# A change to a kernel

A Trainium2 kernel in raw Bass. Each change is traced through the code before it is run; then its result is given, and at the end why.

## The inputs

From the reference program:

~~~python
kernel_name = 'mk_decoder_preln_d1_seqx_r2_3ebc81'
~~~

The reference program's inputs, by name, type and shape:

~~~text
x: float32 [4, 2048, 512]
ctx_1024: float32 [4, 77, 512]
L0_attn_log_dt: float32 [64]
L0_attn_log_Lambda_real: float32 [64]
L0_attn_Lambda_imag: float32 [64]
L0_attn_V: complex64 [64, 64]
L0_attn_Vinv: complex64 [64, 64]
L0_xattn_Wq: float32 [512, 512]
L0_xattn_Wk: float32 [512, 512]
L0_xattn_Wv: float32 [512, 512]
L0_xattn_Wo: float32 [512, 512]
L0_ffn_W_exp: float32 [512, 2048]
L0_ffn_b_exp: float32 [2048]
L0_ffn_up_weights: float32 [11, 1024, 2, 2]
L0_ffn_up_bias: float32 [2048]
L0_ffn_down_weights: float32 [11, 1024, 2, 2]
L0_ffn_W_con: float32 [2048, 512]
L0_ffn_b_con: float32 [512]
L0_ffn_down_bias: float32 [512]
~~~

## The kernel

This version passes the check below. Parts that the changes do not touch are left out, as marked.

~~~python
import concourse.bass as bass
from concourse import mybir
from contextlib import ExitStack
import math
def decoder_layer(nc, x, ctxT, log_dt, log_re, lam_im, vt, vinv, wqT, wkT, wvT, woT, wexpT, bexp, upbias,
                  lo_up, lo_dn, hi_up, hi_dn, wcon, bcon, dbias, ident_in, out):
    F32, F32R, I32 = mybir.dt.float32, mybir.dt.float32r, mybir.dt.int32
    ALU = mybir.AluOpType
    ACT = mybir.ActivationFunctionType
    AX = mybir.AxisListType
    P = 128
    NB, S, D = x.shape
# ... lines 13 to 16 left out
    HD = D // NH
    KC = D // P
    HPC = P // HD
    CK = HPC * L
# ... lines 21 to 25 left out
    VW = [2 * HD, HPC * HD, HPC * HD]
    V_AT = [0, VW[0], VW[0] + VW[1], sum(VW)]
# ... lines 28 to 35 left out
    T = GT // P
    NG = NB * S // GT
# ... lines 38 to 78 left out
    ident = keep.put("ident", [P, P], F32)
# ... lines 80 to 178 left out
    X = r3.put("X", [P, 2 * T, D], F32)
# ... lines 180 to 190 left out
    xth, xtl = [t for _, t in sorted(xth, key=lambda v: v[0])], [t for _, t in sorted(xtl, key=lambda v: v[0])]
    U = nc.alloc_sbuf_tensor_at("U", [P, 4, GT], F32, offset=after_keep + 4 * T * D)
    before = spots[-1] + 8 * GT
# ... lines 194 to 209 left out
    G = [[nc.alloc_sbuf_tensor_at(f"G{q}_{c}", [P, GT], F32, offset=places[4 * c + q]) for c in range(HC)] for q in range(4)]
# ... lines 211 to 214 left out
    with ExitStack() as ctx:
        def sem(name):
            return ctx.enter_context(nc.semaphore(name))
        ps = ctx.enter_context(nc.psum_tensor("ps", [P, 8, 512], F32))
# ... lines 219 to 233 left out
        half_ready, xn1_ready = sem("half_ready"), sem("xn1_ready")
        t1_done, hi1_done, lo1_done = sem("t1_done"), sem("hi1_done"), sem("lo1_done")
        s5_done, x1_ready = sem("s5_done"), sem("x1_ready")
        up_mul, up_add = sem("up_mul"), sem("up_add")
        dn_q, dn_a, dn_b = sem("dn_q"), sem("dn_a"), sem("dn_b")
        dn_p = [sem("dn_p_act"), sem("dn_p_pool")]
        fold_pe = sem("fold_pe")
        fold_out = [sem("fold_out_act"), sem("fold_out_dve")]
        fold_stored = [sem(f"fold_stored{i}") for i in range(4)]
        upb_ready = sem("upb_ready")
        x1_loaded, x2_stored = sem("x1_loaded"), sem("x2_stored")
        wq_loaded, wq_hi, wq_lo = sem("wq_loaded"), sem("wq_hi"), sem("wq_lo")
        wo_loaded, wo_hi, wo_lo = sem("wo_loaded"), sem("wo_hi"), sem("wo_lo")
        k_zero, v_zero, k_loaded, v_loaded = sem("k_zero"), sem("v_zero"), sem("k_loaded"), sem("v_loaded")
        p_zero = sem("p_zero")
        xn2_ready = sem("xn2_ready")
        pre_pe, pre_hi, pre_lo = sem("pre_pe"), sem("pre_hi"), sem("pre_lo")
        pe_slot, act_hi, dve_slot = sem("pe_slot"), sem("act_hi"), sem("dve_slot")
        s_done, top_ready, max_step, e_ready = sem("s_done"), sem("top_ready"), sem("max_step"), sem("e_ready")
        exp_ps, exp_done = sem("exp_ps"), sem("exp_done")
        sum_step, rinv_ready, p_ready = sem("sum_step"), sem("rinv_ready"), sem("p_ready")
        wc_loaded, wc_step, wc_ready = sem("wc_loaded"), sem("wc_step"), sem("wc_ready")
        wc_hi, wc_lo, wc_stored = sem("wc_hi"), sem("wc_lo"), sem("wc_stored")
        ob_loaded, ob_ready, out_stored = sem("ob_loaded"), sem("ob_ready"), sem("out_stored")
        x2_loaded = [sem(f"x2_loaded{i}") for i in range(2)]
        w_loaded = [sem(f"w_loaded{i}") for i in range(RING)]
        xn3_ready, x3_pe, x3_raw, x3_mix = sem("xn3_ready"), sem("x3_pe"), sem("x3_raw"), sem("x3_mix")
        x3_hi, x3_lo = sem("x3_hi"), sem("x3_lo")
        unit_done, first_copied, up_sum, gelu_done = sem("unit_done"), sem("first_copied"), sem("up_sum"), sem("gelu_done")
        mix_done, t1_mixed, t4_half, t4_mixed = sem("mix_done"), sem("t1_mixed"), sem("t4_half"), sem("t4_mixed")
        g_hi, g_lo = sem("g_hi"), sem("g_lo")
        xr_loaded, xr_ready, dn_sum, x_added, x_last = sem("xr_loaded"), sem("xr_ready"), sem("dn_sum"), sem("x_added"), sem("x_last")
        x_pre, last_half = sem("x_pre"), sem("last_half")
        LN_STEPS = 4
        HB = 2
        P_SLOT = {2: 0, 3: 4, 0: 14, 1: 21}
        O_SLOT = {2: 3, 3: 7, 0: 18, 1: 20}
        X_SLOT = (9, 11, 17, 19)
        V_SLOT = (8, 10, 12, 13)
        Q_SLOT = 24
        FIRST_X, FIRST_Q = (8, 9, 10, 11), (17, 24, 25, 27)
        x_slot = lambda g, c: X_SLOT[c] if g else FIRST_X[c]
        q_slot = lambda g, o: Q_SLOT + o if g else FIRST_Q[o]
        FIRST_SLOTS = FIRST_X + FIRST_Q + tuple(P_SLOT[t] + q for t in range(2) for q in range(3))
        SLOT_GROUP = [-1] * 3 + [-2] + [-1] * 3 + [-2] + [-1, 1, -1, 1, -1, -1] + [0] * 3 + [1, -1, 1, -1] + [0] * 3 + [1] * 4
        SLOTS, HI_SLOTS = 28, 24
        hi_slot = lambda n: n - sum(o < n for o in O_SLOT.values())
        A11, S2, A12, S3, S1, A22, S4 = range(PROD)
        B11, T2, B21, T3, T1, T4, B22 = range(PROD)
        Q11, Q12, Q21, Q22 = range(4)
        SPLIT_ORDER = (B11, T3, T2, B21, B22, T4, T1)
        FIRST_ORDER = (B11, B21, T3, T2, T1, T4, B22)
        MIX_BEFORE = {B11: 0, B21: 0, B22: 0, T3: 1, T2: 2, T4: 3, T1: 4}
        X_SOURCE = {B11: 0, T2: 0, T1: 0, T3: 1, T4: 1, B21: 2, B22: 3}
        UP_BANK = {A11: 0, S2: 1, S3: 2, A12: 0, S1: 3, A22: 2, S4: 3}
        DN_BANK = {A11: 0, S2: 2, S3: 4, A12: 0, S1: 2, A22: 4, S4: 2}
        UP_SUMS = SUM_U2, SUM_U3, SUM_22, SUM_21, SUM_12 = range(5)
        GELU_11, GELU_22, GELU_21, GELU_12 = range(4)
        DN_SUMS = DN_U2, DN_U3, DN_11, DN_22, DN_21, DN_12 = range(6)
        TURN_AT = 12
        FIRST_TURN = 0, 1, 4, 5, 2, 3, 6, 7
        X_MIX_AT = 24, 28, 32, 37
        X_HI_AT = 25, 27, 30, 33, 35, 38, 40
        X_LO_AT = 26, 30, 34, 39, 42, 46, 48
        DN_AT = 29, 35, 40, 44, 51, 55
        unit = lambda p, n: 2 * UNITS * p + n + 1
        up_unit = lambda p, c, j: unit(p, PROD * c + j)
        dn_unit = lambda p, e: unit(p, UNITS + e)
        summed = lambda p, c, i: 5 * HC * p + 5 * c + i + 1
        gelued = lambda p, c, i: 4 * HC * p + 4 * c + i + 1
        dn_summed = lambda p, i: 6 * p + i + 1
        copied = lambda p, c: (HC + 1) * p + c + 1
        mixed = lambda p, c, o: 2 * HC * p + 2 * c + (1 if o == T3 else 2)
        split = lambda p, e: UNITS * p + e + 1
        x_split = lambda p, o: PROD * p + (SPLIT_ORDER if p else FIRST_ORDER).index(o) + 1
        def after(eng, s, n):
            if not (isinstance(n, int) and n == 0):
                eng.wait_ge(s, n)
        class Link:
            def __init__(self, eng, s, n=0):
                self.eng, self.s, self.n = eng, s, n
            def __call__(self, ins, meanwhile=None):
                self.n = self.n + 1
                ins.then_inc(self.s, 1)
                if meanwhile:
                    meanwhile()
                self.eng.wait_ge(self.s, self.n)
        class Slots:
# ... lines 322 to 325 left out
            def done(self, ins, n):
                ins.then_inc(self.s, n - self.last)
                self.last = n
# ... lines 329 to 333 left out
        for h in range(HPC):
# ... lines 335 to 340 left out
        assert [(h, c) for h, _, _, c, _ in pieces] == [(0, 0), (1, 0), (1, 1), (2, 1), (3, 1), (3, 2), (3, 2)]
        def split3(pe, bank, parts, first=True, last=True, go_on=False):
            n = 3 * len(parts)
            i = 0
            for ah, al, bh, bl in parts:
                for a, b in ((ah, bh), (ah, bl), (al, bh)):
                    mm = pe.matmul(bank, a, b, start=first and i == 0, stop=last and i == n - 1, skip_group_check=go_on)
# ... lines 348 to 373 left out
        def _(sp):
# ... lines 375 to 389 left out
            sp.dma_start(ident[:, :], ident_in).then_inc(ident_loaded, 16)
# ... lines 391 to 462 left out
            def store_x2(g):
                sp.wait_ge(dve_slot, SLOTS * g + O_SLOT[3] + 1)
# ... lines 465 to 560 left out
        def _(pool):
# ... lines 562 to 564 left out
            def paths(w, up, loaded, ready):
                pool.wait_ge(loaded, 16)
                for s in range(1, LOS):
# ... lines 568 to 575 left out
                    ins = nc.gpsimd.tensor_tensor(new, new, old, ALU.mult)
# ... lines 577 to 630 left out
            def norm(g, has):
                if not has(0):
                    return
                if has(1):
# ... lines 635 to 639 left out
                for t in range(T):
# ... lines 641 to 643 left out
                    for f in range(KC):
                        mul = nc.gpsimd.tensor_tensor(e[:, f], e[:, f], r[:, f].unsqueeze(2).broadcast_to([P, HPC, L]), ALU.mult)
# ... lines 646 to 685 left out
        def _(act):
            A = nc.scalar.activation
            col = lambda k: sm[:, k:k + 1]
            act.wait_ge(s5_dve, 1)
            A(col(13), col(12), ACT.Sin)
            A(col(14), col(12), ACT.Sin, scale=0.5).then_inc(s5_act, 1)
            def apply_tile(xs, xn, t):
                return A(xn[:, t, :], xs[:, t, :], ACT.Identity, bias=nmr[:, t:t + 1], scale=rstd[:, t:t + 1])
# ... lines 694 to 697 left out
            def apply1(g):
                act.wait_ge(ln_ready, g + 1)
                after(act, t1_done, KC * g)
                for t in range(T):
                    pairs = xn1[:, t // 2 * 2 * D:(t // 2 + 1) * 2 * D].rearrange("p (b t n) -> p t b n", t=2, n=HS)
                    A(pairs[:, t % 2], xa[:, g % 4, t, :].rearrange("p (b n) -> p b n", n=HS), ACT.Identity,
                      bias=nmr[:, t:t + 1], scale=rstd[:, t:t + 1]).then_inc(xn1_ready, 1)
            def hi1_piece(g, c):
                act.wait_ge(t1_done, KC * g + c + 1)
                A(xt1h[:, g % 2, c, :], ps[:, c, :], ACT.Copy).then_inc(hi1_done, 1)
# ... lines 708 to 710 left out
            for f in range(KC):
                act.wait_ge(kv_pe, f + 1)
                A(kth[:, f, :], ps[:, 4 + f, 0:NB * L], ACT.Copy).then_inc(kv_hi, 1)
            act.wait_ge(r_zero, 1)
            for k in range(NB):
# ... lines 716 to 718 left out
                for h in range(min(2, NB - k)):
                    half = slice(h * HS, (h + 1) * HS)
                    hi = A(rh[half, (k + h) * HS:(k + h + 1) * HS], ps[half, k, 0:HS], ACT.Copy, scale=2.0)
# ... lines 722 to 725 left out
                A(vsh[:, k, :], ps[0:L, 4 + k, :], ACT.Copy).then_inc(kv_hi, 1)
            for c in range(0, MC, 2):
                act.wait_ge(xu_pe, c + 1)
                A(xu[:, c, 0:D], ps[:, 4 + c % 4, :], ACT.Copy).then_inc(xu_back[0], 1)
# ... lines 730 to 737 left out
            def body(g, m, i, more, ahead):
# ... lines 739 to 743 left out
                A(td[:, 0, 1, :], yd[:, cb, :], ACT.Copy, scale=hiw[:, 1, md, q, 2:3]).then_inc(dn_p[0], 1)
# ... lines 745 to 747 left out
                for d in range(2):
                    after(act, up_add, 4 * g)
                    ca, cb, q = pair(m, i, d)
                    for o in range(2):
                        A(tu[:, d, 2 * o, 0:XW], xu[:, ca, 0:XW], ACT.Copy, scale=hiw[:, 0, m, q, 2 * o:2 * o + 1]).then_inc(up_mul, 1)
                        A(tu[:, d, 2 * o + 1, 0:XW], xu[:, cb, 0:XW], ACT.Copy, scale=hiw[:, 0, m, q, 2 * o + 1:2 * o + 2]).then_inc(up_mul, 1)
# ... lines 754 to 756 left out
            def fold_piece(n):
# ... lines 758 to 760 left out
                A(fold[:, n % FOLD, :], ps[:, n % 8, :], ACT.Copy).then_inc(fold_out[0], 1)
# ... lines 762 to 771 left out
            for c in range(KC):
                act.wait_ge(pre_pe, c + 1)
                A(xt2h[:, c, :], ps[:, 4 + c, :], ACT.Copy).then_inc(pre_hi, 1)
            act.wait_ge(wq_loaded, 16)
            A(wqh[:, :, :], wq_raw[:, :, :], ACT.Copy, scale=SCALE).then_inc(wq_hi, 1)
            for n in range(MC, 2 * MC, 2):
                fold_piece(n)
            for c in range(KC):
                act.wait_ge(pre_pe, KC + c + 1)
                A(woh[:, c, :], ps[:, 4 + c, :], ACT.Copy).then_inc(pre_hi, 1)
                if c == 1:
                    apply2(1)
            def apply3(g, a=0, b=T):
                act.wait_ge(ln_ready, 2 * NG + g + 1)
                xs = X[:, g % 2 * T:(g % 2 + 1) * T]
                for t in range(a, b):
                    ins = apply_tile(xs, xs, t)
                if b == T:
                    ins.then_inc(xn3_ready, 1)
            def raw_x(p, i, bank, to=None):
                act.wait_ge(x3_pe, 8 * p + i + 1)
                if p:
                    act.wait_ge(t1_mixed, HC * (p - 1) + i + 1)
                to = i if to is None else to
                A(rawx[:, to // 2, to % 2, :], ps[:, bank, :], ACT.Copy).then_inc(x3_raw, 1)
            def hi_x3(p, o):
                act.wait_ge(x3_raw, 8 * p + (8 if p or o not in (B11, B21) else 4))
                after(act, x3_mix, 4 * p + MIX_BEFORE[o])
                A(xth[o][:, :, :], rawx[:, X_SOURCE[o]], ACT.Copy).then_inc(x3_hi, 1)
            def high_weights(n):
                act.wait_ge(wc_ready, n + 1)
                A(wc_h[:, :, :], wc_s[:, :, :], ACT.Copy).then_inc(wc_hi, 1)
            def load_table(func):
                act.wait_ge(half_ready, 1)
                A(unused[:, :], mhalf[:, 0:1], func)
            load_table(ACT.Exp)
            his = Slots(act_hi, HI_SLOTS)
            def attn_act(g, has):
                his.start()
                def hi(out, n):
                    act.wait_ge(pe_slot, SLOTS * g + n + 1)
                    bank = ps[:, 4 + n % 4, :]
                    if len(out.shape) == 3:
                        bank = bank[0:out.shape[0]].rearrange("p (j n) -> p j n", j=4)
                    his.done(A(out, bank, ACT.Copy), hi_slot(n))
                def hi_p(t, d, qs=range(3)):
                    if has(d):
                        for q in qs:
                            part = (pth[:, 0:KC], pth[:, KC:2 * KC], pt2[0:KT])[q]
                            hi(part[:, :, t * P:(t + 1) * P], P_SLOT[t] + q)
                def hi_x(c):
                    if has(1):
                        hi(xt2h[:, c, :], x_slot(g, c))
                def hi_v(f):
                    if has(-1):
                        hi(aoh[:, f, :], V_SLOT[f])
                def hi_q(o):
                    if has(1):
                        hi(qh[:, o, :], q_slot(g, o))
                def exp(t):
                    if has(0):
                        act.wait_ge(top_ready, T * g + t + 1)
                        for h in range(HB, HPC):
                            for f in range(KC):
                                at, j = h * KC + f, f * HPC + h
                                e = A(es[t % 2][:, f, h * L:(h + 1) * L], ps[:, h, f * LP:f * LP + L], ACT.Exp,
                                      bias=rmax[:, t % 2, at:at + 1], accum_out=rsum[:, t % 2, j:j + 1])
                        e.then_inc(exp_ps, 1)
                        if t == 0:
                            hi_p(3, -1, range(2, 3))
                        act.wait_ge(e_ready, T * g + t + 1)
                        e = es[t % 2][:, :, 0:HB * L]
                        A(e, e, ACT.Exp).then_inc(exp_done, 1)
                if g == 0:
                    exp(0)
                    for c in range(KC):
                        hi_x(c)
                    exp(1)
                    for j in range(4):
                        act.wait_ge(fold_stored[j], 16 * 2)
                    act.wait_ge(p_zero, 1)
                    hi_p(0, 0)
# ... lines 854 to 868 stand in the diff
                        raw_x(0, i, i, FIRST_TURN[i])
                hi_p(3, -1, range(2 if has(0) else 3))
                exp(0)
                if has(1):
                    apply2(g + 1)
                if g == NG:
                    act.wait_ge(x2_stored, 16 * (NG - 2))
                    act.wait_ge(wc_stored, 32 * NG)
# ... lines 877 to 882 stand in the diff
                hi_v(1)
                hi_x(1)
                if g == NG:
                    apply3(1, 2, T)
                hi_v(2)
                hi_v(3)
                if 2 <= g < NG - 1:
                    high_weights(g)
                if g == NG:
                    hi_x3(0, B21)
                    for i in range(4, 8):
                        raw_x(0, i, i - 4, FIRST_TURN[i])
                    load_table(ACT.Gelu)
# ... lines 896 to 902 stand in the diff
                hi_x(3)
                hi_p(1, 0)
# ... lines 905 to 910 stand in the diff
                    act.wait_ge(x2_stored, 16 * NG)
                dst = G[q][c][:, :]
                A(dst, dst if src is None else src, ACT.Gelu, bias=up_b[:, chunk:chunk + 1]).then_inc(gelu_done, 1)
            def hi_g(p, e):
                o, c = divmod(e, HC)
                if o in (B11, B21, B22):
                    act.wait_ge(gelu_done, gelued(p, c, {B11: GELU_11, B21: GELU_21, B22: GELU_22}[o]))
                    src = G[{B11: Q11, B21: Q21, B22: Q22}[o]][c][:, :]
                elif o in (T2, T3):
                    act.wait_ge(mix_done, mixed(p, c, o))
                    src = G[Q12][c][:, :] if o == T3 else rawx[:, c // 2, c % 2, :]
                else:
                    act.wait_ge(t1_mixed if o == T1 else t4_mixed, HC * p + c + 1)
                    src = G[Q11 if o == T1 else Q21][c][:, :]
                if e >= GR:
                    act.wait_ge(unit_done, dn_unit(p, e - GR))
                elif p:
                    act.wait_ge(unit_done, unit(p, -1))
                A(gh[e % GR][:, :], src, ACT.Copy).then_inc(g_hi, 1)
            for p in range(NP):
                more = p < NP - 1
                for c in range(HC):
                    act.wait_ge(unit_done, up_unit(p, c, A11))
                    if c >= 2:
                        act.wait_ge(up_sum, summed(p, c - 2, SUM_12))
                    elif c:
                        after(act, x_last, p)
                    else:
                        after(act, x_added, 2 * p)
                    A(U[:, 2 - 2 * (c % 2)], ps[:, 4 * (c % 2) + UP_BANK[A11], :], ACT.Copy).then_inc(first_copied, 1)
                    act.wait_ge(unit_done, up_unit(p, c, A12))
                    gelu(p, c, Q11, GELU_11, c, ps[:, 4 * (c % 2) + UP_BANK[A12], :])
                    if c == HC - 1:
                        for e in range(GR):
                            hi_g(p, e)
                    if more and c == 6:
# ... lines 947 to 953 left out
                for e in range(GR, UNITS):
# ... lines 955 to 957 left out
                    if e == HC - 1 + GR:
                        act.wait_ge(unit_done, dn_unit(p, HC - 1))
                        act.wait_ge(up_sum, summed(p, HC - 1, SUM_12))
                        A(U[:, 0:2], ps[:, DN_BANK[A11]:DN_BANK[A11] + 2, :], ACT.Copy).then_inc(first_copied, 1)
# ... lines 962 to 967 left out
        def _(dve):
# ... lines 969 to 971 left out
            def exp(k, w, to):
                x, n, r, p, two = (sm[:, j:j + w] for j in (k, 20, 22, 24, 26))
                link(V.tensor_scalar(x, x, EXP_MAX, -EXP_MAX, ALU.min, ALU.max))
                link(V.tensor_scalar(n, x, 1.0 / math.log(2.0), MAGIC, ALU.mult, ALU.add))
                link(V.tensor_scalar(n, n, MAGIC, None, ALU.subtract))
                V.tensor_scalar(two.bitcast(I32), n, 127.0, 2.0 ** 23, ALU.add, ALU.mult)
                link(V.scalar_tensor_tensor(r, n, -LN2_HI, x, ALU.mult, ALU.add))
                link(V.scalar_tensor_tensor(r, n, -LN2_LO, r, ALU.mult, ALU.add))
                link(V.tensor_scalar(p, r, EXP_SERIES[0], None, ALU.mult))
                for c in EXP_SERIES[1:]:
                    link(V.scalar_tensor_tensor(p, p, c, r, ALU.add, ALU.mult))
                link(V.scalar_tensor_tensor(sm[:, to:to + w], p, 1.0, two, ALU.add, ALU.mult))
            dve.wait_ge(s5_loaded, 80)
            exp(0, 2, 3)
# ... lines 986 to 993 left out
            exp(5, 1, 6)
# ... lines 995 to 1113 left out
            def spread2(g, tiles):
                if tiles[0] == 0:
                    dve.wait_ge(x1_loaded, 16 * g + 16)
                ins = spread(x1[:, g % 4], tiles)
                if tiles[-1] == T - 1:
                    ins.then_inc(ln_step, 1)
            def moments2(g):
                moments(NG + g)
            spread2(0, range(T))
# ... lines 1123 to 1141 left out
            spread2(1, range(T))
            moments2(1)
            for c in range(KC):
                dve.wait_ge(pre_hi, KC + c + 1)
                sub(wol[:, c, :], ps[:, 4 + c, :], woh[:, c, :]).then_inc(pre_lo, 1)
            def spread3(g):
                dve.wait_ge(x2_loaded[g % 2], 16 * (g // 2) + 16)
                spread(X[:, g % 2 * T:(g % 2 + 1) * T], range(T)).then_inc(ln_step, 1)
            def mix_weights(n):
                link = Link(dve, wc_step, 2 * n)
                two = lambda o, a, b, op: V.tensor_tensor(wc_s[:, o], wc_s[:, a], wc_s[:, b], op)
                dve.wait_ge(wc_loaded, 32 * (n + 1))
                link(two(S1, S3, A22, ALU.add))
                two(S3, A11, S3, ALU.subtract)
                link(two(S2, S1, A11, ALU.subtract))
                two(S4, A12, S2, ALU.subtract)
                V.tensor_scalar(wc_s[:, A22], wc_s[:, A22], -1.0, None, ALU.mult).then_inc(wc_ready, 1)
            def low_weights(n, part):
                dve.wait_ge(wc_hi, n + 1)
                ops = slice(0, 4) if part == 0 else slice(4, PROD)
                sub(wc_s[:, ops], wc_s[:, ops], wc_h[:, ops]).then_inc(wc_lo, 1)
            def mix_x(p, i):
                rx = lambda o, a, b, op: V.tensor_tensor(rawx[:, o], rawx[:, a], rawx[:, b], op).then_inc(x3_mix, 1)
                dve.wait_ge(x3_raw, 8 * p + 8)
                if i == 0:
                    rx(1, 3, 1, ALU.subtract)
                    return
                dve.wait_ge(x3_mix, 4 * p + i)
                dve.wait_ge(x3_lo, x_split(p, (B11, T3, T2)[i - 1]))
                if i == 1:
                    rx(0, 1, 0, ALU.add)
                elif i == 2:
                    rx(1, 0, 2, ALU.subtract)
                else:
                    rx(0, 3, 0, ALU.subtract)
            def lo_x3(p, o):
                dve.wait_ge(x3_hi, x_split(p, o))
                sub(xtl[o][:, :, :], rawx[:, X_SOURCE[o]], xth[o][:, :, :]).then_inc(x3_lo, 1)
            los = Slots(dve_slot, SLOTS)
            def attn_dve(g, has):
                los.start()
                def lo(out, hi, n):
                    dve.wait_ge(act_hi, HI_SLOTS * g + hi_slot(n) + 1)
                    bank = ps[:, 4 + n % 4, :]
                    if len(out.shape) == 3:
                        bank = bank[0:out.shape[0]].rearrange("p (j n) -> p j n", j=4)
                    los.done(sub(out, bank, hi), n)
                def lo_p(t, d):
                    if has(d):
                        for q, part, high in ((0, ptl[:, 0:KC], pth[:, 0:KC]), (1, ptl[:, KC:2 * KC], pth[:, KC:2 * KC]),
                                              (2, pt2[KB:KB + KT], pt2[0:KT])):
                            tok = slice(t * P, (t + 1) * P)
                            lo(part[:, :, tok], high[:, :, tok], P_SLOT[t] + q)
                def lo_x(c):
                    if has(1):
                        lo(xt2l[:, c, :], xt2h[:, c, :], x_slot(g, c))
                def lo_v(f):
                    if has(-1):
                        lo(aol[:, f, :], aoh[:, f, :], V_SLOT[f])
                def lo_q(o):
                    if has(1):
                        lo(ql[:, o, :], qh[:, o, :], q_slot(g, o))
                def residual(t, d):
                    if has(d):
                        dve.wait_ge(pe_slot, SLOTS * g + O_SLOT[t] + 1)
                        xs = x1[:, (g + d + 4) % 4, t, :]
                        los.done(V.tensor_tensor(xs, xs, ps[:, 4 + O_SLOT[t] % 4, :], ALU.add), O_SLOT[t])
                def shift(t):
                    if not has(0):
                        return
                    n = T * g + t
                    sc = ps[:, 0:HPC, 0:KC * LP].rearrange("p h (f k) -> p h f k", k=LP)[:, :, :, 0:L]
                    mx = rmax[:, t % 2, :].rearrange("p (h f) -> p h f", f=KC)
                    dve.wait_ge(s_done, n + 1)
                    V.tensor_reduce(mx[:, HB:], sc[:, HB:], AX.X, ALU.max, negate=True).then_inc(top_ready, 1)
                    V.tensor_reduce(mx[:, 0:HB], sc[:, 0:HB], AX.X, ALU.max).then_inc(max_step, 1)
                    dve.wait_ge(max_step, n + 1)
                    V.tensor_tensor(es[t % 2][:, :, 0:HB * L].rearrange("p f (h k) -> p h f k", k=L), sc[:, 0:HB],
                                    mx[:, 0:HB].unsqueeze(3).broadcast_to([P, HB, KC, L]), ALU.subtract).then_inc(e_ready, 1)
                def sums(t):
                    if not has(0):
                        return
                    n = T * g + t
                    dve.wait_ge(exp_done, n + 1)
                    V.tensor_reduce(rsum[:, t % 2, :].rearrange("p (f h) -> p f h", f=KC)[:, :, 0:HB],
                                    es[t % 2][:, :, 0:HB * L].rearrange("p f (h k) -> p f h k", k=L), AX.X, ALU.add).then_inc(sum_step, 1)
                    dve.wait_ge(sum_step, n + 1)
                    dve.wait_ge(exp_ps, n + 1)
# ... lines 1230 to 1254 stand in the diff
                    moments2(g + 1)
                residual(2, -2)
                if g == NG:
                    spread3(1)
                if g == NG + 1:
                    mix_x(0, 3)
# ... lines 1261 to 1269 stand in the diff
                    spread3(0)
                sums(0)
                if g == NG:
                    moments(2 * NG + 1)
                residual(3, -2)
                if g == NG:
                    lo_x3(0, B11)
                if g == NG + 1:
# ... lines 1278 to 1288 stand in the diff
                lo_v(1)
                lo_x(1)
                lo_v(2)
                lo_v(3)
                if g == NG:
# ... lines 1294 to 1300 stand in the diff
                    moments(2 * NG)
                lo_x(2)
                residual(0, -1)
                if g == NG - 1:
                    low_weights(g, 0)
                if g == NG:
                    mix_x(0, 1)
                    lo_x3(0, T3)
                    lo_x3(0, T2)
                sums(2)
                if g == NG - 1:
                    low_weights(g, 1)
                lo_x(3)
                residual(1, -1)
                if g == NG:
                    mix_x(0, 2)
                if g == NG - 1:
                    shift(3)
# ... lines 1319 to 1325 stand in the diff
                    low_weights(g, 0)
                sums(3)
                if 0 <= g < NG - 1:
# ... lines 1329 to 1335 stand in the diff
            add = lambda o, a, b: V.tensor_tensor(o, a, b, ALU.add)
            def lo_g(p, e):
                o, c = divmod(e, HC)
                src = {B11: G[Q11], B21: G[Q21], B22: G[Q22], T3: G[Q12], T1: G[Q11], T4: G[Q21]}
                src = rawx[:, c // 2, c % 2, :] if o == T2 else src[o][c][:, :]
                dve.wait_ge(g_hi, split(p, e))
                sub(gl[e % GR][:, :], src, gh[e % GR][:, :]).then_inc(g_lo, 1)
            def last_adds(p):
                xs = X[:, T:2 * T, 0:HW]
                dve.wait_ge(xr_ready, 2 * p + 2)
                add(xs, xs, U[:, 0:2].rearrange("p a (t n) -> p (a t) n", n=HW)).then_inc(x_pre, 1)
                dve.wait_ge(x_pre, 1)
                for h in range(2):
                    if h == 0:
                        dve.wait_ge(last_half, 1)
                    else:
                        dve.wait_ge(unit_done, unit(p, 2 * UNITS - 1))
                    xs = X[:, T + 2 * h:T + 2 * h + 2, 0:HW]
                    add(xs, xs, ps[:, DN_BANK[S4] + h, :].rearrange("p (t n) -> p t n", n=HW)).then_inc(x_last, 1)
            def dn_add(p, i):
                two = lambda b: ps[:, b:b + 2, :]
                if p == NP - 1 and i == DN_12:
                    dve.wait_ge(dn_sum, dn_summed(p, DN_21))
                    last_adds(p)
                    return
                dve.wait_ge(unit_done, dn_unit(p, HC * {DN_U2: S2, DN_U3: S3, DN_22: S1, DN_11: A12, DN_21: A22, DN_12: S4}[i] + HC - 1))
                u2, u3 = U[:, 0:2], U[:, 2:4]
                if i == DN_U2:
                    dve.wait_ge(first_copied, copied(p, HC))
                    ins = add(u2, two(DN_BANK[S2]), u2)
                elif i == DN_U3:
                    dve.wait_ge(dn_sum, dn_summed(p, DN_U2))
                    ins = add(u3, two(DN_BANK[S3]), u2)
                elif i == DN_22:
                    dve.wait_ge(dn_sum, dn_summed(p, DN_U3))
                    ins = add(u3, two(DN_BANK[S1]), u3)
                elif i == DN_11:
# ... lines 1373 to 1469 left out
        def _(pe):
            def two(bank, a, b, c, d):
                pe.matmul(bank, a, b, start=True, stop=False)
                return pe.matmul(bank, c, d, start=False, stop=True)
# ... lines 1474 to 1499 left out
            def t1(g):
                for h in range(2):
                    pe.wait_ge(xn1_ready, T * g + 2 * h + 2)
                    for b in range(2 * KC):
# ... lines 1504 to 1506 left out
                        mm = pe.transpose(ps[:, c, at:at + P], xn1[:, (h * 2 * KC + b) * P:(h * 2 * KC + b + 1) * P], ident[:, :])
# ... lines 1508 to 1552 left out
            def turn2(bank, c):
                for t in range(T):
                    mm = pe.transpose(bank[:, t * P:(t + 1) * P], xn2[:, t, c * P:(c + 1) * P], ident[:, :])
                return mm
            def query(bank, o):
                cols = slice(o * P, (o + 1) * P)
                return split3(pe, bank, [(wqh[:, k, cols], wql[:, k, cols], xt2h[:, k, :], xt2l[:, k, :]) for k in range(KC)])
# ... lines 1560 to 1576 left out
            for n in range(MC, 2 * MC):
# ... lines 1578 to 1580 left out
                bank = fold_bank(n)
                for k in range(KC):
                    mm = pe.transpose(bank[:, k * P:(k + 1) * P], xu[:, c, k * P:(k + 1) * P], ident[:, :])
# ... lines 1584 to 1589 left out
            def turn3(p, i, bank):
                pe.wait_ge(xn3_ready, 2 * p + (2 if p else 1 + i // 2 % 2))
                grp, f = i // 2 % 2, i // 4 * 2 + i % 2
                for t in range(T):
                    mm = pe.transpose(ps[:, bank, t * P:(t + 1) * P], X[:, grp * T + t, f * P:(f + 1) * P], ident[:, :])
                mm.then_inc(x3_pe, 1)
            slots = Slots(pe_slot, SLOTS)
            def attn_pe(g, has):
                slots.start()
                def bank(n):
# ... lines 1600 to 1606 left out
                def scores(t):
                    if not has(0):
# ... lines 1609 to 1620 left out
                    for f in range(KC):
                        cols = slice(f * LP, (f + 1) * LP)
                        for i, (q, k) in enumerate(((q_hi, kh), (q_hi, kl), (q_lo, kh))):
                            for h in range(HPC):
# ... lines 1625 to 1627 left out
                def turn_p(t, d):
                    if not has(d):
                        return
                    pe.wait_ge(p_ready, T * g + T * d + t + 1)
                    for q in range(3):
                        b = bank(P_SLOT[t] + q)
                        for j in range(4):
                            keys = es[t % 2][:, j, q * P:min(q * P + P, CKP)]
                            mm = pe.transpose(b[0:keys.shape[1], j * P:(j + 1) * P], keys, ident[:, :])
                        slots.done(mm, P_SLOT[t] + q)
                def turn_x(c):
                    if not has(1):
                        return
                    if c == 0:
                        pe.wait_ge(xn2_ready, g + 2)
                    slots.done(turn2(bank(x_slot(g, c)), c), x_slot(g, c))
                def values(f):
                    if not has(-1):
                        return
                    if f == 0:
                        pe.wait_ge(dve_slot, SLOTS * g + P_SLOT[3] + 3)
                        pe.wait_ge(v_loaded, (g + GB - 1) // GB * 16 * 2 * len(pieces))
                    b = bank(V_SLOT[f])
                    passes = [(c, v, pt[:, KC * c + f, :]) for c in (1, 0) for v, pt in ((vh, pth), (vh, ptl), (vl, pth))]
                    passes[3:3] = [(2, v, pt2[:, f, :]) for v in (vh, vl)]
                    passes.append(passes.pop(1))
                    for i, (c, v, pt) in enumerate(passes):
                        mm = pe.matmul(b[0:VW[c]], v[:, f, V_AT[c]:V_AT[c + 1]], pt,
                                       start=(i == 0), stop=(i == len(passes) - 1))
                    slots.done(mm, V_SLOT[f])
                def project(t, d):
                    if not has(d):
                        return
                    if t == 0:
                        pe.wait_ge(dve_slot, SLOTS * g + V_SLOT[-1] + 1)
                        pe.wait_ge(wo_lo, 1)
                    tok = slice(t * P, (t + 1) * P)
                    slots.done(split3(pe, bank(O_SLOT[t]), [(aoh[:, f, tok], aol[:, f, tok], woh[:, f, :], wol[:, f, :])
                                                            for f in range(KC)]), O_SLOT[t])
                def turn_q(os):
                    if has(1):
# ... lines 1669 to 1679 stand in the diff
                    turn_p(1, 0)
                    scores(3)
                    turn_q(range(1, KC))
                    return
                turn_p(2, -1)
                project(2, -2)
                if g == NG:
                    pe.wait_ge(e_ready, T * NG)
                    pe.wait_ge(exp_ps, T * NG)
                    for i in range(4):
                        turn3(0, FIRST_TURN[i], i)
# ... lines 1691 to 1696 stand in the diff
                values(1)
                turn_x(1)
                values(2)
                values(3)
                if g == NG:
                    for i in range(4):
                        pe.wait_ge(x3_raw, i + 1)
                        turn3(0, FIRST_TURN[4 + i], i)
                turn_p(0, 0)
                scores(2)
                turn_x(2)
                project(0, -1)
                turn_x(3)
                project(1, -1)
                turn_p(1, 0)
                scores(3)
                turn_q(range(KC))
            attn_loop(pe, attn_pe)
            def weights(p, n):
                b = n // WB
                if n % WB == 0:
                    pe.wait_ge(w_loaded[b % RING], 16 * ((UNITS * p + b) // RING + 1))
                w = ring[:, b % RING, n % WB]
                return w[:, 0], w[:, 1]
            def up(p, c, j):
                wh, wl = weights(p, PROD * c + j)
                if c == 0:
                    pe.wait_ge(x3_lo, x_split(p, j))
                if j == A12:
                    pe.wait_ge(first_copied, copied(p, c))
                elif j == A22:
                    pe.wait_ge(up_sum, summed(p, c, SUM_U3))
                elif j == S4:
                    pe.wait_ge(up_sum, summed(p, c, SUM_22))
                elif c >= 2:
                    if j == A11:
                        pe.wait_ge(gelu_done, gelued(p, c - 2, GELU_11))
                    else:
                        pe.wait_ge(up_sum, summed(p, c - 2, {S2: SUM_U2, S3: SUM_21, S1: SUM_12}[j]))
                elif p == 0:
                    if c == 0:
                        pe.wait_ge(x3_raw, 8)
                    else:
                        pe.wait_ge(dve_slot, SLOTS * (NG + 1) + O_SLOT[3] + 1)
# ... lines 1741 to 1746 left out
                bank = ps[:, 4 * (c % 2) + UP_BANK[j], :]
                split3(pe, bank, [(wh[:, k * P:(k + 1) * P], wl[:, k * P:(k + 1) * P], xth[j][:, k, :], xtl[j][:, k, :]) for k in range(2)],
# ... lines 1749 to 1806 left out
    return np.concatenate(out, axis=1)
# ... lines 1808 to 1852 left out
~~~

## The check

Each version is built for the chip and then run in the instruction-level simulator with its race detector on. The run must end, and the outputs must be finite and agree with the reference within bounds. A version can fail by a data race, a semaphore race, a deadlock, NaN or inf, wrong values, a read of memory that it has not written, or a refusal by the build. The simulator fills memory that was never written with NaN and refuses most reads of bytes that still belong to an earlier tile.

## Change 1, to the kernel above

~~~diff
--- before.py
+++ after.py
@@ -854,15 +854,15 @@
                     exp(2)
                     hi_q(0)
                     hi_p(1, 0)
+                    exp(3)
                     hi_q(1)
-                    exp(3)
                     hi_q(2)
                     hi_q(3)
-                    high_weights(0)
+                    return
+                hi_p(2, -1)
+                if g == 1:
                     act.wait_ge(wo_loaded, 16)
                     A(woh[:, :, :], wo_raw[:, :, :], ACT.Copy).then_inc(wo_hi, 1)
-                    return
-                hi_p(2, -1)
                 if g == NG:
                     apply3(0)
                     for i in range(4):
@@ -877,6 +877,8 @@
                     hi_x3(0, B11)
                 hi_v(0)
                 hi_x(0)
+                if g == 1:
+                    high_weights(0)
                 if g == NG:
                     apply3(1, 0, 2)
                 exp(1)
@@ -896,7 +898,7 @@
                     for o in FIRST_ORDER[2:]:
                         hi_x3(0, o)
                 hi_p(0, 0)
-                if g in (1, NG - 1):
+                if g == NG - 1:
                     high_weights(g)
                 hi_x(2)
                 exp(2)
@@ -905,6 +907,8 @@
                 exp(3)
                 for o in range(KC):
                     hi_q(o)
+                    if g == 1 and o == 0:
+                        high_weights(1)
             attn_loop(act, attn_act)
             def gelu(p, c, q, i, chunk, src=None):
                 if p == 0 and c == HC - 2 and i == 0:
@@ -1230,25 +1234,27 @@
                     V.reciprocal(rinv[:, t % 2, :], rsum[:, t % 2, :]).then_inc(rinv_ready, 1)
                 if g == 0:
                     shift(0)
+                    spread2(2, range(0, 2))
                     sums(0)
                     shift(1)
                     for c in range(KC):
                         lo_x(c)
                     sums(1)
+                    spread2(2, range(2, T))
                     shift(2)
                     for j in range(4):
                         dve.wait_ge(fold_stored[j], 16 * 2)
                     dve.wait_ge(p_zero, 1)
                     lo_p(0, 0)
-                    mix_weights(0)
                     sums(2)
+                    shift(3)
                     lo_q(0)
                     lo_p(1, 0)
-                    shift(3)
+                    sums(3)
                     lo_q(1)
                     lo_q(2)
+                    mix_weights(0)
                     lo_q(3)
-                    sums(3)
                     return
                 lo_p(2, -1)
                 if has(1) and g > 1:
@@ -1261,9 +1267,6 @@
                     lo_x3(0, T1)
                 shift(0)
                 if g == 1:
-                    low_weights(0, 0)
-                    low_weights(0, 1)
-                    spread2(2, range(T))
                     moments2(2)
                 lo_p(3, -1)
                 if g == NG - 1:
@@ -1278,11 +1281,11 @@
                     lo_x3(0, T4)
                     lo_x3(0, B22)
                 shift(1)
+                lo_v(0)
+                lo_x(0)
                 if g == 1:
                     dve.wait_ge(wo_hi, 1)
                     sub(wol[:, :, :], wo_raw[:, :, :], woh[:, :, :]).then_inc(wo_lo, 1)
-                lo_v(0)
-                lo_x(0)
                 if 2 <= g < NG:
                     mix_weights(g)
                 sums(1)
@@ -1294,7 +1297,8 @@
                     lo_x3(0, B21)
                     mix_x(0, 0)
                 if g == 1:
-                    mix_weights(g)
+                    low_weights(0, 0)
+                    low_weights(0, 1)
                 lo_p(0, 0)
                 shift(2)
                 if g == NG - 1:
@@ -1319,7 +1323,9 @@
                 lo_p(1, 0)
                 if not (g == NG - 1):
                     shift(3)
-                if has(2):
+                if g == 1:
+                    mix_weights(g)
+                if has(2) and g > 1:
                     spread2(g + 2, range(0, 3))
                 lo_q(0)
                 if 0 <= g < NG - 1:
@@ -1329,7 +1335,7 @@
                     low_weights(g, 1)
                 lo_q(1)
                 if has(2):
-                    spread2(g + 2, range(3, T))
+                    spread2(g + 2, range(3 if g > 1 else 0, T))
                 lo_q(2)
                 lo_q(3)
             attn_loop(dve, attn_dve)
@@ -1669,11 +1675,16 @@
                         pe.wait_ge(dve_slot, SLOTS * g + x_slot(g, 3) + 1)
                         for o in os:
                             slots.done(query(bank(q_slot(g, o)), o), q_slot(g, o))
+                def keep_clock(n):
+                    for _ in range(n):
+                        pe.matmul(ps[:, HPC - 1, 3 * P:4 * P], ident[:, :], ident[:, :], start=True, stop=True)
                 if g == 0:
                     scores(0)
                     for c in range(KC):
                         turn_x(c)
+                    keep_clock(4)
                     scores(1)
+                    keep_clock(13)
                     turn_p(0, 0)
                     scores(2)
                     turn_q(range(1))
@@ -1691,6 +1702,8 @@
                 scores(0)
                 turn_p(3, -1)
                 project(3, -2)
+                if g == 1:
+                    keep_clock(7)
                 scores(1)
                 values(0)
                 turn_x(0)
~~~

### Trace

1. The diff in order.
   - ACT, g=0: `exp(3)` moves ahead of `hi_q(1)`. `high_weights(0)` and the `wo` high split leave g=0; the split goes to the start of g=1.
   - ACT, g=1: `high_weights(0)` follows `hi_x(0)`. `high_weights(1)` follows `hi_q(0)`.
   - DVE, g=0: `spread2(2, ...)` is added in two parts. `shift(3)` now precedes `lo_q(0)`, `sums(3)` follows `lo_p(1, 0)`, and `mix_weights(0)` follows `lo_q(2)`.
   - DVE, g=1: `low_weights(0, ...)`, `mix_weights(1)`, the `wol` subtraction and `spread2(3, ...)` move.
   - PE: `keep_clock` adds 4, 13 and 7 matmuls into `ps[:, HPC - 1, 384:512]`, with no wait and no increment.

2. Constants. The assert over `pieces` has heads 0 to 3, so HPC is 4. Score banks are 0 to 3, and `keep_clock` writes bank 3. Slot banks are 4 + n % 4. `FIRST_X` = 8, 9, 10, 11 gives banks 4, 5, 6, 7. P for t=0 is 14, 15, 16 (banks 6, 7, 4). Q0 is slot 17 (bank 5). P for t=1 is 21, 22, 23 (banks 5, 6, 7).

3. Does the `wo` move break the weight split? ACT performs it at the start of g=1 and then increments `wo_hi`. DVE waits `wo_hi` 1 after `lo_x(0)`. PE waits `wo_lo` only in `project(0, d)`, with `has(d)` needed. `project(0, -1)` in g=1 comes after `turn_x(2)`. DVE reaches the subtraction after `lo_v(0)` and `lo_x(0)`, which need PE slots 8 and 9, issued earlier. No circle is seen here.

4. Do the weight moves keep their order? DVE: `mix_weights(0)` in g=0, `low_weights(0, ...)` in g=1, then `mix_weights(1)` after `shift(3)`, then the later `low_weights(g, ...)` calls. ACT: `high_weights(0)` after `hi_x(0)`, `high_weights(1)` after `hi_q(0)`. `low_weights(0)` waits `wc_hi` 1, whose ACT instruction sits before `exp(1)`, and DVE `sums(1)` stands near it without a reverse wait. `high_weights(1)` waits `wc_ready` 2, from DVE before `lo_q(0)`. DVE `lo_q(0)` waits `hi_q(0)`, and `hi_q(0)` precedes `high_weights(1)`. This closes on the printed order. The stores and loads of `wc_s` are left out.

5. `spread2(2, range(0, 2))` waits `x1_loaded` 48 inside g=0. The load of group 2 into `x1[:, 2]` stands in left-out lines, as does what it waits for. The parts end with tile T-1, so `ln_step` rises once as before, and `moments2(2)` still follows in g=1.

6. Does the new g=0 order of DVE fit the PE order? The PE lines, unchanged apart from `keep_clock`, run `turn_p(0, 0)`, `scores(2)`, `turn_q(range(1))`, `turn_p(1, 0)`, `scores(3)`, `turn_q(range(1, KC))`. The DVE lines now run `lo_p(0, 0)`, `sums(2)`, `shift(3)`, `lo_q(0)`, `lo_p(1, 0)`, `sums(3)`.

7. The values run by hand. `shift(3)` executes `dve.wait_ge(s_done, n + 1)` with n = T * 0 + 3, so it needs `s_done` 4, the fourth tile of scores. `scores(3)` supplies that and stands on PE behind `turn_p(1, 0)`. DVE issues `lo_q(0)` only after that wait.

8. What does `turn_p(1, 0)` need? Its q=0 writes slot 21, bank 4 + 1 = 5. The previous user of bank 5 in g=0 is slot 17, written by `turn_q(range(1))` with `query(bank(q_slot(0, 0)), 0)`. Its readers are `hi_q(0)` on ACT and `lo_q(0)` on DVE; the latter does `sub(out, bank, hi)` and then `los.done(..., 17)`, which brings `dve_slot` to 18. The body of `bank(n)` is left out. Slot 21 overwrites the columns that `lo_q(0)` reads, and the baseline passes the race check, so PE has to be held there until that read is done.

9. Can another printed wait be that hold? `turn_p(1, 0)` waits `p_ready` 2, which comes from tile 1's probabilities and says nothing of slot 17. Only DVE's slot count records the last read of bank 5. In the old order DVE ran `sums(2)`, `lo_q(0)`, `lo_p(1, 0)`, `shift(3)`, so slot 17 was freed before DVE asked for `s_done` 4.

10. The circle in the new order: PE at slot 21 awaits `dve_slot` 18. DVE awaits `s_done` 4 before `lo_q(0)` can raise it. `s_done` 4 comes from `scores(3)`, behind slot 21 on PE. ACT finishes `hi_q(0)` but stops at `hi_p(1, 0)`, which needs `pe_slot` 22. Nothing outside these three raises either count. If slot 21 had no such hold, it would overwrite bank 5 before `lo_q(0)` reads it.

11. `keep_clock(13)` follows `scores(1)` at once, while `shift(1)` on DVE reads `sc[:, HB:]`, banks 2 and 3, and `exp(1)` on ACT reads `ps[:, 3, ...]`. The new matmuls write bank 3 with no wait on either. The Trainium skill's page on PSUM states that a TensorE write and a VectorE or ScalarE access to one bank and quadrant collide even at disjoint columns. The columns 384 to 511 are apart from the scores only if KC * LP is at most 384, and LP is left out. This is a second fault, at an earlier point of the run, if the check works by bank rather than by bytes.

12. `keep_clock(4)` before `scores(1)` has the same shape against `exp(0)`, since `turn_x` waits only `xn2_ready` and its own slots. `keep_clock(7)` in g=1 sits before `scores(1)`, also ahead of any wait for tile 0's readers.

13. Weighing. The circle of step 10 does not depend on timing: PE, DVE and ACT all stop inside g=0. The bank 3 overlap is real by the chip's rule but touches spare-looking columns, so whether it is reported first is less sure. The forecast is a deadlock in the first attention group, with a bank conflict as the main alternative.

Verdict before the run: it deadlocks (chance of passing: 6 in 100).

### Result

The version failed with a data race.

~~~text
PsumBankConflict: PSUM bank conflict (core 0): DVE READ(ps) and the earlier PE WRITE(ps) both use PSUM bank 3, partitions 0-31, and nothing orders them: the earlier instruction is PE instruction #1318 and engine DVE is only synchronized with PE instructions through #1300.
Prior Instruction I-15571 :  PE Matmult out=[dt.float32@ps_set+1920:[[4096, 128], [1, 128]]] in=[dt.float32@ident_49_set:[[128, 128], [1, 128]], dt.float32@ident_49_set:[[128, 128], [1, 128]]] start_tensor_calc=True stop_tensor_calc=True tile_size=(128, 128) tile_position=(0, 0) 
Current Instruction I-9567 : DVE TensorReduce wait:S[s_done]>=1 out=[dt.float32@rmax_61_set+8:[[32, 128], [1, 8]]] in=[dt.float32@ps_set+1024:[[4096, 128], [512, 2], [78, 4], [1, 77]]] op=AluOpType.max axis=AxisListType.X negate=True  update:S[top_ready]++1
~~~

## Trying a fix

Step 12 names it: `keep_clock(4)` writes ps+1920 (bank 3, column 384) while `shift(0)`, waiting `s_done` 1, reduces banks 2 and 3. All three calls need their readers finished; bank 0 after `e_ready` serves, since only DVE reads it. Step 10's circle, likely hidden, needs `lo_q(0)` before `shift(3)`.

~~~diff
--- before.py
+++ after.py
@@ -1248,6 +1248,6 @@
                     lo_p(0, 0)
                     sums(2)
+                    lo_q(0)
                     shift(3)
-                    lo_q(0)
                     lo_p(1, 0)
                     sums(3)
@@ -1676,14 +1676,15 @@
                         for o in os:
                             slots.done(query(bank(q_slot(g, o)), o), q_slot(g, o))
-                def keep_clock(n):
+                def keep_clock(n, t):
+                    pe.wait_ge(e_ready, T * g + t + 1)
                     for _ in range(n):
-                        pe.matmul(ps[:, HPC - 1, 3 * P:4 * P], ident[:, :], ident[:, :], start=True, stop=True)
+                        pe.matmul(ps[:, 0, 3 * P:4 * P], ident[:, :], ident[:, :], start=True, stop=True)
                 if g == 0:
                     scores(0)
                     for c in range(KC):
                         turn_x(c)
-                    keep_clock(4)
+                    keep_clock(4, 0)
                     scores(1)
-                    keep_clock(13)
+                    keep_clock(13, 1)
                     turn_p(0, 0)
                     scores(2)
@@ -1704,5 +1705,5 @@
                 project(3, -2)
                 if g == 1:
-                    keep_clock(7)
+                    keep_clock(7, 0)
                 scores(1)
                 values(0)
~~~

`e_ready` follows DVE's maximum and subtraction on bank 0, and ACT's `exp` reads only banks 2 and 3. The next DVE read waits for a later `s_done`. `shift(0)` and `shift(1)` need nothing that PE issues after the new waits, so no circle appears. With `lo_q(0)` first, slot 21 can be freed. The remaining risk is the left-out loads behind the early `spread2(2, ...)` and the moved weight mixing, which may hide another deadlock or race. Chance of passing: 72 in 100.

The patched version passed the check.

The run confirms that the patched version, not run on a chip, is free of the conflict; none of the waits, the move to bank 0 and the `lo_q(0)` swap was tested alone, and the circle rests on the left-out body of `bank(n)`. "Step 12 names it" is partly false: that step names `exp(0)` as the reader. The filler now waits for `e_ready`, so it no longer overlaps the shift.

## Why change 1 failed

The rule, from the PSUM page of the Trainium skill, goes by bank and 32-partition quadrant, so the scores' 4 * 78 = 312 columns do not help. Before the change, PE wrote bank 3 in g=0 and g=1 only through the scores, whose left-out waits likely protected the readers. On a chip, overlapping accesses raise `PSUM_COLLISION` and mostly return wrong data to the reader, even at disjoint columns.

The trace in hindsight. The forecast was wrong in step 13, which put the circle of steps 7 to 10 first. Step 11 had the right mechanism and even placed it "at an earlier point of the run", then made the fault depend on whether the check works by bank or by bytes. The rule it had just cited goes by bank and quadrant, which makes the width of the scores irrelevant, and the check follows it.

Step 12 reached the very call, `keep_clock(4)`, but named only `exp(0)`. It missed DVE's `V.tensor_reduce(mx[:, HB:], sc[:, HB:], ...)` in `shift(0)`, which reads bank 3 after only `dve.wait_ge(s_done, n + 1)`. Both stand in the printed code. `shift(0)` comes long before `shift(3)`, so the conflict is met before any circle.

The circle is likely, but no run showed it: it assumes that PE waits for slot 17's DVE read before slot 21. The patched version does not have it, since `lo_q(0)` again precedes `shift(3)`.

To carry over. When a change adds a TensorE write to a PSUM bank that ScalarE or VectorE also accesses, list every access of theirs to that bank and quadrant and find what orders each against the new write; separate columns are no protection.
